# A change to a kernel

A Trainium2 kernel in raw Bass. Each change is traced through the code before it is run; then its result is given, and at the end why.

## The inputs

The reference program's inputs, by name, type and shape:

~~~text
x: float32 [64, 128, 128]
adj: int32 [64, 128, 128]
L0_gnn_a0: float32 [128]
L0_gnn_a1: float32 [128]
L0_gnn_a2: float32 [128]
L0_gnn_a3: float32 [128]
L0_ffn_Wq_pk: float32 [128, 1024]
L0_ffn_pk_keys: float32 [2, 128, 8, 64]
L0_ffn_Wq: float32 [128, 1024]
L0_ffn_keys_table: float32 [131072, 128]
L0_ffn_values_table: float32 [131072, 128]
L0_ffn_Wo: float32 [1024, 128]
L1_gnn_gamma1: float32 [128]
L1_gnn_beta1: float32 [128]
L1_gnn_gamma2: float32 [128]
L1_gnn_beta2: float32 [128]
L1_gnn_W1: float32 [128, 512]
L1_gnn_b1: float32 [512]
L1_gnn_W2: float32 [512, 128]
L1_gnn_b2: float32 [128]
L1_ffn_W_fx: float32 [512, 128]
L1_ffn_b_fx: float32 [512]
L1_ffn_W_x: float32 [512, 128]
L1_ffn_b_x: float32 [512]
L1_ffn_W_slice: float32 [64, 64]
L1_ffn_b_slice: float32 [64]
L1_ffn_temperature: float32 [1, 8, 1, 1]
L1_ffn_hy_in_w: float32 [1168, 512]
L1_ffn_hy_conv_w: float32 [640, 3]
L1_ffn_hy_conv_b: float32 [640]
L1_ffn_hy_dt_bias: float32 [8]
L1_ffn_hy_A_log: float32 [8]
L1_ffn_hy_D: float32 [8]
L1_ffn_hy_fcD_w: float32 [8, 512]
L1_ffn_hy_norm_w: float32 [512]
L1_ffn_hy_out_w: float32 [512, 512]
L1_ffn_out_w: float32 [128, 512]
L1_ffn_out_b: float32 [128]
~~~

## The kernel

This version passes the check below. Parts that the changes do not touch are left out, as marked.

~~~python
from contextlib import ExitStack
import concourse.bass as bass
from concourse import mybir
F32 = mybir.dt.float32
I32 = mybir.dt.int32
U32 = mybir.dt.uint32
ALU = mybir.AluOpType
ACT = mybir.ActivationFunctionType
AX = mybir.AxisListType
B, T, D = 64, 128, 128
HEADS, DK = 8, 64
KEYS, TOPK = 128, 16
ROW = 2 * D
# ... lines 14 to 16 left out
SH, SL, SP_ = 8, 64, 64
DI = SH * SP_
NS = 64
KC = DI // 128
PROJ = 2 * DI + 2 * NS + 2 * SH
XBC, DT = DI, 2 * DI + 2 * NS
EPS = 1e-5
LOWEST = -3.4028235e38
MASKED = -3.0e38
# ... lines 26 to 32 stand in the diff
GROUPS = TOPK // GROUP
RING = 8
# ... lines 35 to 40 stand in the diff
    ("wfx", DI), ("bfx_row", DI), ("bslice_row", SL), ("temp_row", SH), ("inw", KC * PROJ),
    ("convw", 6 * 3), ("convb", 6), ("dtb_row", 2 * SH), ("alog_row", 2 * SH), ("fcd", KC * SH),
    ("dp_row", SH), ("normw", KC), ("hyout", KC * DI), ("outw", KC * D),
]
FACTORS = [("wqpk_t", 16 * D), ("keys_t", 16 * KEYS), ("wx", SH * D), ("bx", SH), ("wslice_t", SL)]
class Tiles:
    pass
def places(table):
    at, found = 0, {}
    for name, width in table:
# ... lines 51 to 56 stand in the diff
load_done const_done fold_row fold_mm fold_out
vector_steps scalar_steps
hand_idx hand_w hand_h2T hand_kv hand_x3
a_x_in a_adj_in a_var a_rstd a_h a_hT_ps a_hT a_hTa a_scores a_alpha a_p a_pT_ps a_pT a_o a_h2
a_h2T_ps a_h2T a_sim_ps a_sims a_wdiff a_wexp
g_vec_used g_pe_used g_diag g_head_ps g_head
c_adj_in c_q_ps c_q c_k_ps c_k c_s_ps c_max c_p c_pn c_pT_ps c_pT c_o_ps c_o c_wo c_var c_rstd
# ... lines 64 to 79 stand in the diff
def over(ap, parts, rows, cols, dim):
    return ap.unsqueeze(dim).broadcast_to([parts, rows, cols])
def lay_out_memory(nc, ctx):
    def sb(name, shape, dtype=F32):
        return ctx.enter_context(nc.sbuf_tensor(name, shape, dtype))
# ... lines 85 to 87 left out
    m.ring = sb("ring", [128, RING, GROUP, ROW])
    m.factors = m.ring[0:64].rearrange("p a b c -> p (a b c)")[:, 0:FACTOR_COLS]
    m.f = {k: m.factors[:, a:b] for k, (a, b) in FACTOR_AT.items()}
    m.wsim = sb("wsim", [128, 16 * KEYS])
    m.wslice = sb("wslice", [128, SH * SL])
    m.lbias = sb("lbias", [128, SH * SL])
    m.ea = sb("ea", [64, 2 * SH])
    m.invt = sb("invt", [128, SH])
    m.ident = sb("ident", [128, 128])
# ... lines 97 to 102 left out
    m.iota = sb("iota", [128, CAND])
# ... lines 104 to 112 left out
    m.w_g = sb("w_g", [128, HEADS * TOPK])
    m.kv_g = sb("kv_g", [128, HEADS, ROW])
    m.kv_c = sb("kv_c", [128, HEADS, ROW])
# ... lines 116 to 130 left out
    m.sims = sb("sims", [128, 16, KEYS])
    m.top = sb("top", [128, 16, TOPK])
    m.topi = sb("topi", [128, 16, TOPK], U32)
    m.idxf = sb("idxf", [128, 2, HEADS, TOPK])
# ... lines 135 to 142 stand in the diff
    m.diag = sb("diag", [128, GROUP, 128])
    m.cadj = sb("cadj", [128, 128], I32)
    m.cbias = sb("cbias", [128, 128])
    m.cq = sb("cq", [128, HEADS, 128])
# ... lines 147 to 172 left out
    m.dz = sb("dz", [128, SH, SL])
    m.dnm = sb("dnm", [128, SH])
    m.dsw = sb("dsw", [128, SH, SL])
    m.dfx = sb("dfx", [128, SH, SP_ + 1])
    m.dden = sb("dden", [64, SH])
    m.dstn = sb("dstn", [64, SH, SP_])
    m.dswT = sb("dswT", [128, KC, 128])
# ... lines 180 to 192 stand in the diff
    m.dMf = sb("dMf", [64, SH, SL + 1])
    m.dMb = sb("dMb", [64, SH, SL + 1])
    m.dxn = sb("dxn", [64, SH, SP_])
    m.dfd = sb("dfd", [64, SH])
# ... lines 197 to 204 left out
    m.A0, m.A1, m.G0 = for_name("A0"), for_name("A1"), for_name("G0")
    m.C0, m.C1 = for_name("C0"), for_name("C1")
    m.D0, m.D1, m.D2 = for_name("D0"), for_name("D1"), for_name("D2")
    return m
def heads4(bank, n=128):
    return bank[:, 0:4 * n].rearrange("p (h n) -> p h n", h=4)
def set_up(nc, m, s, params, factors):
    with nc.Block(no_gpsimd_drain=True) as block:
# ... lines 213 to 242 left out
        def _(act):
            act.wait_ge(s["load_done"], 32)
            act.wait_ge(s["fold_mm"], 1)
            for c, bank in enumerate((m.A0, m.A1, m.C0, m.C1)):
                act.activation(m.wsim[:, 512 * c:512 * (c + 1)], bank[:, :], ACT.Copy).then_inc(s["scalar_steps"], 1)
            act.wait_ge(s["fold_row"], 1)
            act.activation(m.ea[:, :], m.ea[:, :], ACT.Exp).then_inc(s["scalar_steps"], 1)
        @block.tensor
        def _(pe):
# ... lines 252 to 256 left out
            for h in range(SH):
                last = pe.matmul(m.D0[:, SL * h:SL * (h + 1)], m.f["wx"][:, D * h:D * (h + 1)], m.f["wslice_t"],
# ... lines 259 to 261 left out
            for h in range(SH):
                last = pe.matmul(m.D1[:, SL * h:SL * (h + 1)], m.sims[0:64, h, :], m.f["wslice_t"],
# ... lines 264 to 266 left out
        def _(dve):
            chain = Chain(dve, s["vector_steps"])
            def step(instruction):
# ... lines 270 to 276 stand in the diff
            step(dve.memset(m.ones[:, :], 1.0))
            step(dve.tensor_scalar(m.invt[:, :], m.p["temp_row"], TEMP_MIN, None, ALU.max))
            step(dve.reciprocal(m.invt[:, :], m.invt[:, :]))
            for k in range(KC):
                cols = m.p["hyout"][:, DI * k:DI * (k + 1)]
                step(dve.tensor_scalar(cols, cols, m.p["normw"][:, k:k + 1], None, ALU.mult))
            dve.wait_ge(s["const_done"], 2)
            step(dve.tensor_copy(m.identf[:, :], m.ident[0:64, 0:64]))
            step(dve.tensor_copy(m.identb[:, :], m.ident[0:64, 0:64]))
            step(dve.memset(m.identf[:, 0:1], 0.0))
            step(dve.memset(m.identb[:, SL - 1:SL], 0.0))
            step(dve.tensor_copy(m.identrep[:, :, :], over(m.ident[0:64, 0:64], 64, SH, SL, 1)))
            by_head = over(m.invt[:, :], 128, SH, SL, 2)
# ... lines 290 to 292 left out
            step(dve.tensor_tensor(wslice, m.D0[:, :].rearrange("p (h g) -> p h g", h=SH), by_head, ALU.mult))
            step(dve.tensor_tensor(lbias, m.D1[:, :].rearrange("p (h g) -> p h g", h=SH),
                                   over(m.p["bslice_row"], 128, SH, SL, 1), ALU.add))
            step(dve.tensor_tensor(lbias, lbias, by_head, ALU.mult))
def turn(nc, m, s, dram, a=None, g=None, c=None, d=None):
    do_a, do_g, do_c, do_d = a is not None, g is not None, c is not None, d is not None
    p = m.p
# ... lines 300 to 307 stand in the diff
            if do_a:
                sp.dma_start(m.ax[:, :], dram["x"][a]).then_inc(s["a_x_in"], 16)
                sp.dma_start(m.aadj[:, :], dram["adj"][a]).then_inc(s["a_adj_in"], 16)
            if do_c:
# ... lines 312 to 317 left out
        def _(pool):
            if not do_g:
                return
            pool.wait_ge(s["hand_idx"], 1)
# ... lines 322 to 328 stand in the diff
                        out=m.ring[:, n % RING, k, :], out_offset=None, in_=dram["table"],
                        in_offset=bass.IndirectOffsetOnAxis(ap=m.idx_g[:, i:i + 1], axis=0),
                    ).then_inc(s["gathered"][n % RING], 16)
        @block.tensor
        def _(pe):
            def transpose(out, in_, n):
                return pe.transpose(out, in_, m.ident[0:n, 0:n])
            def stage_a(slot):
# ... lines 337 to 351 left out
                if 9 <= slot < 13:
                    k = slot - 9
                    pe.wait_ge(s["a_h2T"], 1)
                    if k >= 2:
                        pe.wait_ge(s["a_sims"], k - 1)
                    pe.matmul((m.A1, m.A0)[k % 2][:, :], m.hand_a[:, 1, :], m.wsim[:, 512 * k:512 * (k + 1)],
# ... lines 358 to 373 stand in the diff
                if k in (1, 2):
                    half = k - 1
                    pe.wait_ge(s["hand_h2T"], 1)
                    bank = heads4((m.C0, m.C1)[half])
                    for j in range(4):
                        h = 4 * half + j
# ... lines 380 to 382 left out
                if k in (3, 4):
                    half = k - 3
                    pe.wait_ge(s["hand_kv"], 1)
                    pe.wait_ge(s["c_q"], half + 1)
                    bank = heads4((m.C0, m.C1)[half])
                    for j in range(4):
                        last = transpose(bank[:, j, :], m.kv_c[:, 4 * half + j, 0:D], 128)
                    last.then_inc(s["c_k_ps"], 1)
                if k in (5, 6):
                    half = k - 5
                    pe.wait_ge(s["c_k"], half + 1)
                    bank = heads4((m.C0, m.C1)[half])
# ... lines 395 to 398 left out
                if k in (8, 9):
                    half = k - 8
# ... lines 401 to 405 left out
                if k in (10, 11):
                    half = k - 10
                    pe.wait_ge(s["c_pT"], half + 1)
# ... lines 409 to 422 left out
                if k in (16, 17):
                    half = k - 16
# ... lines 425 to 427 left out
                if k in (19, 20):
                    half = k - 19
                    pe.wait_ge(s["c_gp"], 1)
# ... lines 431 to 456 left out
            def stage_d(k):
# ... lines 458 to 473 left out
                if k == 6:
# ... lines 475 to 482 left out
                    last.then_inc(s["d_stT_ps"], 1)
                if k == 7:
                    pe.wait_ge(s["d_stT"], 1)
                    pe.wait_ge(s["d_swT"], 1)
                    for j in range(KC):
                        last = pe.matmul(m.D2[0:64, :], m.dstT[:, j, :], inw[:, j, 0:DI],
                                         start=(j == 0), stop=(j == KC - 1))
                    last.then_inc(s["d_z_ps"], 1)
# ... lines 491 to 493 left out
                    last.then_inc(s["d_dt_ps"], 1)
                    for q in range(6):
                        first = XBC + 128 * min(q, 4) + 64 * (q == 5)
                        rows = 128 if q < 4 else 64
                        for j in range(KC):
                            last = pe.matmul(m.D1[0:rows, 64 * q:64 * (q + 1)], inw[:, j, first:first + rows],
                                             m.dstT[:, j, :], start=(j == 0), stop=(j == KC - 1))
                    last.then_inc(s["d_x_ps"], 1)
                if k == 10:
                    pe.wait_ge(s["d_ed"], 1)
                    pe.matmul(m.D1[0:64, :], m.ones[:, :], m.ded[:, 0, :, :], start=True, stop=True)
                    pe.matmul(m.D2[0:64, :], m.ones[:, :], m.ded[:, 1, :, :], start=True, stop=True)\
                        .then_inc(s["d_DA_ps"], 1)
                    pe.wait_ge(s["d_xc"], 1)
                    pe.matmul(m.D0[0:64, 0:SL], m.dxc[0:64, 4, :], m.dxc[0:64, 5, :], start=True, stop=True)\
                        .then_inc(s["d_G_ps"], 1)
                if k == 11:
                    pe.wait_ge(s["d_Gs"], 1)
                    fcd = p["fcd"].rearrange("p (k n) -> p k n", k=KC)
                    for j in range(KC):
                        last = pe.matmul(m.D0[0:64, 0:SH], m.dxc[:, j, :], fcd[:, j, :],
# ... lines 515 to 517 left out
                    for j in range(KC):
                        last = transpose(m.D1[0:64, 128 * j:128 * (j + 1)], m.dxc[:, j, :], 128)
                    last.then_inc(s["d_xn_ps"], 1)
                if k == 12:
                    pe.wait_ge(s["d_xn"], 1)
                    for h in range(SH):
                        cols = slice(SP_ * h, SP_ * (h + 1))
                        pe.matmul(m.D2[0:64, cols], m.dMf[:, h, 0:SL], m.dxn[:, h, :], start=True, stop=False)
                        last = pe.matmul(m.D2[0:64, cols], m.dMb[:, h, 1:SL + 1], m.dxn[:, h, :],
# ... lines 527 to 564 left out
        def _(act):
            steps = Chain(act, s["scalar_steps"])
            def copy(out, in_):
                return act.activation(out, in_, ACT.Copy)
            def rstd(out, mv, ready):
                steps.did(act.activation(out[:, 0:1], mv[:, 1:2], ACT.Ln, bias=m.eps[:, :]))
                steps.ready()
                act.activation(out[:, 1:2], out[:, 0:1], ACT.Exp, scale=-0.5).then_inc(ready, 1)
            def stage_a(slot):
# ... lines 574 to 576 left out
                if slot == 2:
                    act.wait_ge(s["a_hT_ps"], 1)
                    copy(m.ahT[:, :], m.A0[:, 0:128]).then_inc(s["a_hT"], 1)
                if slot == 4:
                    act.wait_ge(s["a_alpha"], 1)
                    act.activation(m.ap[:, :], m.alpha[:, :], ACT.Exp, bias=m.anm[:, 0:1],
                                   accum_out=m.anm[:, 1:2]).then_inc(s["a_p"], 1)
                if slot == 5:
                    act.wait_ge(s["a_pT_ps"], 1)
                    copy(m.apT[:, :], m.A0[:, 0:128]).then_inc(s["a_pT"], 1)
# ... lines 587 to 589 left out
                if slot == 8:
                    act.wait_ge(s["a_h2T_ps"], 1)
                    copy(m.hand_a[:, 1, :], m.A0[:, 0:128]).then_inc(s["a_h2T"], 1)
                if 9 <= slot < 13:
# ... lines 594 to 623 stand in the diff
                last.then_inc(ready, 1)
            def stage_c(k):
                for first, at, ready, out in ((1, s["c_q_ps"], s["c_q"], m.cq), (3, s["c_k_ps"], s["c_k"], m.ck),
                                              (8, s["c_pT_ps"], s["c_pT"], m.cpT), (10, s["c_o_ps"], s["c_o"], m.coT),
                                              (19, s["c_gpT_ps"], s["c_gpT"], m.cpT)):
                    if k in (first, first + 1):
                        half = k - first
                        act.wait_ge(at, half + 1)
# ... lines 632 to 638 stand in the diff
                if k == 15:
                    act.wait_ge(s["c_nT_ps"], 1)
                    act.activation(m.cnT[:, :], m.C1[:, 0:128], ACT.Identity, bias=p["gb_cols"][:, 1:2],
# ... lines 642 to 648 stand in the diff
                if k == 23:
                    act.wait_ge(s["c_n2T_ps"], 1)
                    act.activation(m.cy2T[:, :], m.C1[:, 0:128], ACT.Identity, bias=p["gb_cols"][:, 3:4],
                                   scale=p["gb_cols"][:, 2:3]).then_inc(s["c_y2T"], 1)
                if k == 24:
                    act.wait_ge(s["c_hid_ps"], 1)
                    for f in range(FF):
# ... lines 656 to 661 stand in the diff
                    rstd(m.drstd, m.dmv, s["d_rstd"])
                if k == 2:
                    act.wait_ge(s["d_uT_ps"], 1)
                    copy(m.duT[:, :], m.D0[:, 0:128]).then_inc(s["d_uT"], 1)
                if k == 4:
                    act.wait_ge(s["d_z"], 1)
                    act.activation(m.dsw[:, :, :], m.dz[:, :, :], ACT.Exp).then_inc(s["d_e"], 1)
                if k == 6:
                    act.wait_ge(s["d_swT_ps"], 1)
                    copy(m.dswT[:, :, :], heads4(m.D2)).then_inc(s["d_swT"], 1)
                    act.wait_ge(s["d_stT_ps"], 1)
                    copy(m.dstT[:, :, :], heads4(m.D0, 64)).then_inc(s["d_stT"], 1)
                if k == 7:
                    act.wait_ge(s["d_x_ps"], 1)
                    copy(m.dxp[:, 0:4, 2:SL + 2], heads4(m.D1, 64))
                    copy(m.dxp[0:64, 4:6, 2:SL + 2], m.D1[0:64, 256:384].rearrange("p (a b) -> p a b", a=2))\
                        .then_inc(s["d_xp"], 1)
                if k == 8:
                    act.wait_ge(s["d_dta"], 1)
                    steps.did(act.activation(m.ddta[:, :], m.ddta[:, :], ACT.Exp))
                    steps.ready()
                    act.activation(m.ddta[:, :], m.ddta[:, :], ACT.Ln, bias=m.one[0:64, :]).then_inc(s["d_ln"], 1)
                    act.wait_ge(s["d_xp"], 1)
                    for q in range(6):
                        rows = 128 if q < 4 else 64
                        last = act.activation(m.dxc[0:rows, q, :], m.dxp[0:rows, q, 2:SL + 2], ACT.Identity,
# ... lines 688 to 700 stand in the diff
                if k == 11:
                    act.wait_ge(s["d_xn_ps"], 1)
                    copy(m.dxn[:, :, :], m.D1[0:64, :].rearrange("p (h c) -> p h c", h=SH)).then_inc(s["d_xn"], 1)
                if k == 13:
                    act.wait_ge(s["d_yg"], 1)
                    steps.did(act.activation(m.dsq, m.dyg[:, :, :].rearrange("p h c -> p (h c)"), ACT.Square,
                                             accum_out=m.dss[:, 0:1]))
                    steps.ready()
                    steps.did(act.activation(m.dss[:, 1:2], m.dss[:, 0:1], ACT.Ln, bias=m.eps[0:64, :],
                                             scale=1.0 / DI))
                    steps.ready()
                    act.activation(m.dss[:, 0:1], m.dss[:, 1:2], ACT.Exp, scale=-0.5).then_inc(s["d_rr"], 1)
                if k == 14:
                    act.wait_ge(s["d_ygT_ps"], 1)
                    copy(m.dygT[:, :, :], heads4(m.D0, 64)).then_inc(s["d_ygT"], 1)
                if k == 15:
                    act.wait_ge(s["d_ot_ps"], 1)
                    copy(m.dobd[0:64, :, 0:64], m.D1[0:64, 0:256].rearrange("p (q g) -> p q g", q=KC))
                    copy(m.dobd[64:128, :, 64:128], m.D1[64:128, 0:256].rearrange("p (q g) -> p q g", q=KC))\
                        .then_inc(s["d_obd"], 1)
# ... lines 721 to 726 stand in the diff
                if do_a:
                    stage_a(slot)
                if do_c and slot in c_at:
                    stage_c(c_at[slot])
                if do_d and slot in d_at:
                    stage_d(d_at[slot])
# ... lines 733 to 735 left out
        def _(dve):
            chain = Chain(dve, s["vector_steps"])
            def step(instruction):
                chain.did(instruction)
                chain.ready()
            def moments(x, stats, mv, ready):
                step(dve.bn_stats(stats, x))
# ... lines 743 to 755 stand in the diff
                    x = first[:, :, i0:i0 + rows].unsqueeze(3).broadcast_to([128, HEADS, rows, cols])
                    y = second[:, :, 0:cols].unsqueeze(2).broadcast_to([128, HEADS, rows, cols])
                    if rows == 1:
# ... lines 759 to 765 stand in the diff
                    dve.wait_ge(s["a_x_in"], 16)
                    moments(m.ax[:, :], m.ast[:, :], m.amv[:, :], s["a_var"])
                if slot == 1:
# ... lines 769 to 771 left out
                    for k in range(4):
                        dve.tensor_scalar(m.amask[:, k, :], m.aadj[:, :], float(k + 1), None, ALU.is_equal)
                    step(dve.memset(m.alpha[:, :], NEG_INF / SLOPE))
                if slot == 2:
                    dve.wait_ge(s["a_hT"], 1)
                    for k in range(4):
                        last = dve.tensor_scalar(m.ahTa[:, k, :], m.ahT[:, :], p["a_cols"][:, k:k + 1], None, ALU.mult)
                    last.then_inc(s["a_hTa"], 1)
                if slot == 3:
# ... lines 781 to 783 left out
                    step(dve.scalar_tensor_tensor(out=m.alpha[:, :], in0=m.alpha[:, :], scalar=SLOPE,
                                                  in1=m.alpha[:, :], op0=ALU.mult, op1=ALU.max))
                    dve.tensor_reduce(m.anm[:, 0:1], m.alpha[:, :], AX.X, ALU.max, negate=True).then_inc(s["a_alpha"], 1)
                if slot == 4:
                    dve.wait_ge(s["a_p"], 1)
                    step(dve.reciprocal(m.anm[:, 2:3], m.anm[:, 1:2]))
                if slot == 6:
                    dve.wait_ge(s["a_o"], 1)
                    step(dve.scalar_tensor_tensor(out=m.hand_a[:, 0, :], in0=m.A1[:, 0:128], scalar=m.anm[:, 2:3],
                                                  in1=m.ax[:, :], op0=ALU.mult, op1=ALU.add))
                    moments(m.hand_a[:, 0, :], m.ast[:, :], m.amv[:, :], s["a_var"])
# ... lines 795 to 828 stand in the diff
                    step(dve.tensor_tensor(m.w_a[:, :].rearrange("p (h k) -> p h k", h=HEADS), m.fin[:, :, :],
# ... lines 830 to 836 stand in the diff
                    dve.wait_ge(s["gathered"][n % RING], gathered_by(n))
                for k in (2 * second, 2 * second + 1):
                    i = h * TOPK + r * GROUP + k
                    row, weight, acc = m.ring[:, n % RING, k, :], m.w_g[:, i:i + 1], m.kv_g[:, h, :]
                    if r == 0 and k == 0:
                        if h == 0 and do_c:
                            dve.wait_ge(s["hand_kv"], 1)
                        step(dve.tensor_scalar(acc, row, weight, None, ALU.mult))
                    else:
                        step(dve.scalar_tensor_tensor(out=acc, in0=row, scalar=weight, in1=acc,
                                                      op0=ALU.mult, op1=ALU.add))
                if second:
                    dve.sem_inc(s["g_vec_used"], 1)
            def stage_c(k):
                if k == 0:
                    dve.wait_ge(s["c_adj_in"], 16)
                    step(dve.tensor_scalar(m.cbias[:, :], m.cadj[:, :], 0.0, 1.0, ALU.is_gt, ALU.subtract))
                    step(dve.tensor_scalar(m.cbias[:, :], m.cbias[:, :], -MASKED, None, ALU.mult))
                if k in (5, 6):
                    half = k - 5
                    dve.wait_ge(s["c_s_ps"], half + 1)
# ... lines 858 to 863 left out
                if k == 7:
                    dve.wait_ge(s["c_p"], 1)
                    step(dve.reciprocal(m.crs[:, :], m.csum[:, :]))
                    dve.tensor_tensor(m.catt[:, :, :], m.catt[:, :, :], over(m.crs[:, :], 128, HEADS, 128, 2),
                                      ALU.mult).then_inc(s["c_pn"], 1)
# ... lines 869 to 876 left out
                if k == 14:
# ... lines 878 to 881 left out
                    dve.tensor_tensor(m.cqkv[:, :], m.cqkv[:, :], p["be1_row"], ALU.add).then_inc(s["c_qkv"], 1)
                if k == 15:
                    dve.wait_ge(s["c_nT"], 1)
                    dve.tensor_tensor(m.cqm[:, :, :], over(m.cnT[:, :], 128, GH, 128, 1),
                                      over(m.headmask[:, :], 128, GH, 128, 2), ALU.mult).then_inc(s["c_qm"], 1)
                if k in (16, 17):
                    half = k - 16
                    dve.wait_ge(s["c_g_ps"], half + 1)
                    step(dve.scalar_tensor_tensor(out=m.catt[:, 4 * half:4 * half + 4, :],
                                                  in0=heads4((m.C0, m.C1)[half]), scalar=float(GD) ** -0.5,
                                                  in1=over(m.cbias[:, :], 128, 4, 128, 1),
                                                  op0=ALU.mult, op1=ALU.add))
                if k == 17:
                    dve.tensor_reduce(m.cnm[:, :], m.catt[:, :, :], AX.X, ALU.max, negate=True).then_inc(s["c_gmax"], 1)
                if k == 18:
                    dve.wait_ge(s["c_gp"], 1)
                    step(dve.reciprocal(m.crs[:, :], m.csum[:, :]))
                if k == 21:
                    dve.wait_ge(s["c_go"], 1)
                    step(dve.tensor_tensor(m.cxp[:, :].rearrange("p (h c) -> p h c", h=GH),
                                           m.C0[:, 0:128].rearrange("p (h c) -> p h c", h=GH),
                                           over(m.crs[:, :], 128, GH, GD, 2), ALU.mult))
                    step(dve.tensor_tensor(m.cxp[:, :], m.cxp[:, :], m.cy[:, :], ALU.add))
                    moments(m.cxp[:, :], m.cst[:, :], m.cmv[:, :], s["c_var"])
                if k == 22:
                    dve.wait_ge(s["c_rstd"], 3)
                    normalize(m.cn[:, :], m.cxp[:, :], m.cmv, m.crstd).then_inc(s["c_n2"], 1)
                    step(dve.tensor_tensor(m.cres[:, :], m.cxp[:, :], m.cx2[:, :], ALU.add))
                    step(dve.tensor_tensor(m.cres[:, :], m.cres[:, :], p["b2_row"], ALU.add))
# ... lines 911 to 919 stand in the diff
                if k == 1:
                    dve.wait_ge(s["d_rstd"], 1)
                    normalize(m.du[:, :], m.x3_d[:, :], m.dmv, m.drstd).then_inc(s["d_u"], 1)
                    step(dve.tensor_tensor(m.dres[:, :], m.x3_d[:, :], p["outb_row"], ALU.add))
                if k == 3:
                    dve.wait_ge(s["d_l_ps"], 1)
                    step(dve.tensor_tensor(m.dz[:, :, :].rearrange("p h g -> p (h g)"), m.D1[:, :], m.lbias[:, :],
                                           ALU.add))
                    step(dve.tensor_reduce(m.dnm[:, :], m.dz[:, :, :], AX.X, ALU.max, negate=True))
                    dve.tensor_tensor(m.dz[:, :, :], m.dz[:, :, :], over(m.dnm[:, :], 128, SH, SL, 2),
                                      ALU.add).then_inc(s["d_z"], 1)
                if k == 4:
                    dve.wait_ge(s["d_fx_ps"], 1)
                    dve.tensor_tensor(m.dfx[:, :, 0:SP_], m.D0[:, :].rearrange("p (h c) -> p h c", h=SH),
                                      p["bfx_row"].rearrange("p (h c) -> p h c", h=SH), ALU.add)
                    dve.wait_ge(s["d_e"], 1)
                    step(dve.tensor_reduce(m.dnm[:, :], m.dsw[:, :, :], AX.X, ALU.add))
                    step(dve.reciprocal(m.dnm[:, :], m.dnm[:, :]))
                    dve.tensor_tensor(m.dsw[:, :, :], m.dsw[:, :, :], over(m.dnm[:, :], 128, SH, SL, 2),
                                      ALU.mult).then_inc(s["d_sw"], 1)
                if k == 5:
                    dve.wait_ge(s["d_st_ps"], 1)
                    sums = [bank[0:64, 0:4 * (SP_ + 1)].rearrange("p (h c) -> p h c", h=4) for bank in (m.D0, m.D1)]
                    for half in range(2):
                        step(dve.tensor_scalar(m.dden[:, 4 * half:4 * half + 4], sums[half][:, :, SP_], EPS, None,
                                               ALU.add))
                    step(dve.reciprocal(m.dden[:, :], m.dden[:, :]))
                    for half in range(2):
                        last = dve.tensor_tensor(m.dstn[:, 4 * half:4 * half + 4, :], sums[half][:, :, 0:SP_],
                                                 over(m.dden[:, 4 * half:4 * half + 4], 64, 4, SP_, 2), ALU.mult)
                    last.then_inc(s["d_stn"], 1)
                if k == 7:
                    dve.wait_ge(s["d_dt_ps"], 1)
                    step(dve.tensor_tensor(m.ddt[:, :], m.D0[0:64, 0:2 * SH], p["dtb_row"][0:64], ALU.add))
# ... lines 954 to 961 stand in the diff
                    dve.tensor_tensor(m.ddA[:, :], m.ddt[:, :], m.ea[:, :], ALU.mult).then_inc(s["d_dtA"], 1)
                    dve.wait_ge(s["d_tap"], 1)
                    for tap in (1, 0):
                        for q in range(6):
                            rows = 128 if q < 4 else 64
                            last = dve.scalar_tensor_tensor(
# ... lines 968 to 987 stand in the diff
                    starts = m.identrep[:, :, :].rearrange("p h t -> p (h t)")
                    dve.tensor_tensor_scan(flat[:, 0, :], m.D1[0:64, :], starts, 0.0, ALU.mult, ALU.add)
                    step(dve.tensor_tensor_scan(flat[:, 1, ::-1], m.D2[0:64, ::-1], starts[:, ::-1], 0.0,
                                                ALU.mult, ALU.add))
                    dve.wait_ge(s["d_Gs"], 1)
                    for way in range(2):
                        last = dve.tensor_tensor(m.dL[:, way, :, :], m.dL[:, way, :, :],
                                                 over(m.dG[:, :], 64, SH, SL, 1), ALU.mult)
                    step(last)
                    for way, out in enumerate((m.dMf[:, :, 1:SL + 1], m.dMb[:, :, 0:SL])):
                        last = dve.tensor_tensor(out, m.dL[:, way, :, :],
                                                 over(m.ddt[:, SH * way:SH * (way + 1)], 64, SH, SL, 2), ALU.mult)
                    last.then_inc(s["d_M"], 1)
                if k == 11:
                    dve.wait_ge(s["d_fd_ps"], 1)
                    step(dve.tensor_tensor(m.dfd[:, :], m.D0[0:64, 0:SH], p["dp_row"][0:64], ALU.add))
                if k == 12:
                    dve.wait_ge(s["d_xn"], 1)
                    step(dve.tensor_tensor(m.dyg[:, :, :], m.dxn[:, :, :], over(m.dfd[:, :], 64, SH, SP_, 2), ALU.mult))
# ... lines 1007 to 1012 stand in the diff
                    dve.wait_ge(s["d_rr"], 1)
                    dve.tensor_scalar(m.dyg[:, :, :], m.dyg[:, :, :], m.dss[:, 0:1], None, ALU.mult)\
                        .then_inc(s["d_ygn"], 1)
                if k == 17:
                    dve.wait_ge(s["d_f_ps"], 1)
                    dve.tensor_tensor(m.dout[:, :], m.D0[:, 0:D], m.dres[:, :], ALU.add).then_inc(s["d_out"], 1)
            if do_g:
                dve.tensor_copy(m.idx_g[:, :], m.idx_a[:, :]).then_inc(s["hand_idx"], 1)
                dve.tensor_copy(m.w_g[:, :], m.w_a[:, :]).then_inc(s["hand_w"], 1)
            if do_d:
                step(dve.tensor_copy(m.x3_d[:, :], m.x3_c[:, :]))
            if do_c:
# ... lines 1025 to 1028 left out
            for slot in range(SLOTS):
                if do_a:
                    stage_a(slot)
                if do_c and slot in c_at:
# ... lines 1033 to 1037 left out
def two_layers(nc, x, adj, table, params, factors, out, graphs=B):
    dram = {"x": x, "adj": adj, "table": table, "out": out}
    with ExitStack() as ctx:
        m = lay_out_memory(nc, ctx)
        s = {name: ctx.enter_context(nc.semaphore(name)) for name in SIGNALS}
        s["gathered"] = [ctx.enter_context(nc.semaphore(f"gathered{i}")) for i in range(RING)]
        first, last = s["load_done"].num, s["d_stored"].num
        assert last - first + 1 == len(SIGNALS)
        def again():
            nc.vector.sem_clear(range(first, last + 1))
# ... lines 1048 to 1065 left out
def lay_out_inputs(i):
# ... lines 1067 to 1070 left out
    def rows(v, n=128):
# ... lines 1072 to 1122 left out
~~~

## The check

Each version is built for the chip and then run in the instruction-level simulator with its race detector on. The run must end, and the outputs must be finite and agree with the reference within bounds. A version can fail by a data race, a semaphore race, a deadlock, NaN or inf, wrong values, a read of memory that it has not written, or a refusal by the build. The simulator fills memory that was never written with NaN and refuses most reads of bytes that still belong to an earlier tile.

## Change 1, to the kernel above

~~~diff
--- before.py
+++ after.py
@@ -26,7 +26,8 @@
 NEG_INF = -9000000000000000.0
 SLOPE = 0.2
 TEMP_MIN = 1e-6
-CLAMP = 80.0
+LOG_MAX = 80.0
+EXP_LN = "natural_log_exp_and_others"
 RECTS = [(0, 1, 16), (1, 1, 8), (2, 2, 5), (4, 4, 3), (8, 8, 1)]
 CAND = sum(r * c for _, r, c in RECTS)
 GROUP = 4
@@ -35,6 +36,8 @@
 G_LAG = 3
 SLOTS = 2 * HEADS * GROUPS + G_LAG + 1
 JUNK = 4
+FINAL, FINAL_SLOTS = 36, 5
+VECTOR_HEADS = (0, 4)
 PARAMS = [
     ("a_cols", 4), ("wq", HEADS * D), ("wo", HEADS * D), ("gb_cols", 4), ("b1_cols", FF),
     ("g1_row", D), ("be1_row", D), ("b2_row", D), ("outb_row", D), ("w1", FF * 128), ("w2", FF * D),
@@ -51,6 +54,10 @@
         found[name] = (at, at + width)
         at += width
     return found, at
+TENSOR_HEADS = tuple(h for h in range(HEADS) if h not in VECTOR_HEADS)
+def groups_before(h, r):
+    heads = VECTOR_HEADS if h in VECTOR_HEADS else TENSOR_HEADS
+    return heads.index(h) * GROUPS + r
 PARAM_AT, PARAM_COLS = places(PARAMS)
 FACTOR_AT, FACTOR_COLS = places(FACTORS)
 SIGNALS = """
@@ -64,16 +71,16 @@
 c_n c_nT_ps c_nT c_qkv c_qm c_g_ps c_gsc c_gmax c_gp c_gpT_ps c_gpT c_go c_n2 c_n2T_ps c_y2T
 c_hid_ps c_gelu c_mlp
 d_var d_rstd d_u d_uT_ps d_uT d_l_ps d_z d_e d_fx_ps d_fx d_sw d_st_ps d_stn d_swT_ps d_swT
-d_stT_ps d_stT d_z_ps d_x_ps d_dt_ps d_xp d_dta d_zc d_tap d_ln d_ez d_dtA d_xcl d_dA d_ex d_ed
+d_stT_ps d_stT d_z_ps d_x_ps d_dt_ps d_xp d_dta d_silz d_tap d_ln d_dtA d_conv d_dA d_ed
 d_xc d_DA_ps d_G_ps d_Gs d_M d_xn_ps d_fd_ps d_xn d_y_ps d_yg d_rr d_ygn d_ygT_ps d_ygT d_ot_ps
 d_obd d_R_ps d_R d_f_ps d_out d_stored
 """.split()
 class Chain:
     def __init__(self, engine, semaphore):
         self.engine, self.semaphore, self.n = engine, semaphore, 0
-    def ready(self):
-        if self.n:
-            self.engine.wait_ge(self.semaphore, self.n)
+    def ready(self, behind=0):
+        if self.n > behind:
+            self.engine.wait_ge(self.semaphore, self.n - behind)
     def did(self, instruction):
         self.n += 1
         instruction.then_inc(self.semaphore, 1)
@@ -135,8 +142,8 @@
     m.cs = sb("cs", [128, HEADS, CAND])
     m.ci = sb("ci", [128, HEADS, CAND])
     m.fin = sb("fin", [128, HEADS, TOPK])
-    m.pos = sb("pos", [128, TOPK], U32)
-    m.posf = sb("posf", [128, TOPK])
+    m.pos = sb("pos", [128, 2, TOPK], U32)
+    m.posf = sb("posf", [128, 2, TOPK])
     m.junk = sb("junk", [128, JUNK, CAND])
     m.chosen = sb("chosen", [128, HEADS, TOPK])
     m.wsum = sb("wsum", [128, HEADS])
@@ -180,13 +187,11 @@
     m.dstT = sb("dstT", [128, KC, 64])
     m.dxp = sb("dxp", [128, 6, SL + 2])
     m.dxc = sb("dxc", [128, 6, SL])
-    m.dex = sb("dex", [128, 6, SL])
     m.ddt = sb("ddt", [64, 2 * SH])
     m.ddtm = sb("ddtm", [64, 2 * SH])
     m.ddta = sb("ddta", [64, 2 * SH])
     m.ddA = sb("ddA", [64, 2 * SH])
-    m.dzc = sb("dzc", [64, DI])
-    m.dsilz = m.dzc
+    m.dsilz = sb("dsilz", [64, DI])
     m.ded = sb("ded", [64, 2, SH, SL])
     m.dL = sb("dL", [64, 2, SH, SL])
     m.dG = sb("dG", [64, SL])
@@ -270,7 +275,7 @@
                 chain.did(instruction)
                 chain.ready()
             dve.wait_ge(s["load_done"], 32)
-            dve.tensor_scalar(m.ea[:, :], m.p["alog_row"][0:64], CLAMP, None, ALU.min).then_inc(s["fold_row"], 1)
+            dve.tensor_scalar(m.ea[:, :], m.p["alog_row"][0:64], LOG_MAX, None, ALU.min).then_inc(s["fold_row"], 1)
             dve.tensor_copy(m.sims[0:64, 0:SH, :], over(m.f["bx"], 64, SH, 128, 2)).then_inc(s["fold_out"], 1)
             step(dve.memset(m.eps[:, :], EPS))
             step(dve.memset(m.one[:, :], 1.0))
@@ -300,8 +305,8 @@
     def gathered_by(n):
         per_turn = HEADS * GROUPS // RING
         return (g * per_turn + n // RING + 1) * (16 * GROUP)
-    c_at = {(5 * k) // 2: k for k in range(26)}
-    d_at = {(7 * k) // 2 + 1: k for k in range(18)}
+    c_at = {(9 * k) // 4: k for k in range(26)}
+    d_at = {3 * k + 1: k for k in range(18)}
     with nc.Block(no_gpsimd_drain=True) as block:
         @block.sync
         def _(sp):
@@ -322,7 +327,9 @@
             for n in range(HEADS * GROUPS):
                 h, r = divmod(n, GROUPS)
                 if n >= RING:
-                    pool.wait_ge(s["g_pe_used"] if h % 2 else s["g_vec_used"], (h // 2 - 1) * GROUPS + r + 1)
+                    before = h - RING // GROUPS
+                    used = s["g_vec_used"] if before in VECTOR_HEADS else s["g_pe_used"]
+                    pool.wait_ge(used, groups_before(before, r) + 1)
                 for k in range(GROUP):
                     i = h * TOPK + r * GROUP + k
                     pool.indirect_dma_start(
@@ -358,16 +365,16 @@
                               start=True, stop=True).then_inc(s["a_sim_ps"], 1)
             def stage_g(slot):
                 n, second = divmod(slot - G_LAG, 2)
-                if second or not 0 <= n < HEADS * GROUPS or n // GROUPS % 2 == 0:
+                if second or not 0 <= n < HEADS * GROUPS or n // GROUPS in VECTOR_HEADS:
                     return
                 h, r = divmod(n, GROUPS)
-                turn_of_pe = (h // 2) * GROUPS + r
+                i = TENSOR_HEADS.index(h)
                 pe.wait_ge(s["gathered"][n % RING], gathered_by(n))
-                pe.wait_ge(s["g_diag"], turn_of_pe + 1)
-                if r == 0 and h > 1:
-                    pe.wait_ge(s["g_head"], h // 2)
+                pe.wait_ge(s["g_diag"], groups_before(h, r) + 1)
+                if r == 0 and i >= 2:
+                    pe.wait_ge(s["g_head"], i - 1)
                 for k in range(GROUP):
-                    last = pe.matmul(m.G0[:, 0:ROW], m.diag[:, k, :], m.ring[:, n % RING, k, :],
+                    last = pe.matmul(m.G0[:, ROW * (i % 2):ROW * (i % 2 + 1)], m.diag[:, k, :], m.ring[:, n % RING, k, :],
                                      start=(r == 0 and k == 0), stop=(r == GROUPS - 1 and k == GROUP - 1))
                 last.then_inc(s["g_pe_used"], 1)
             def stage_c(k):
@@ -594,30 +601,31 @@
                     k = slot - 9
                     act.wait_ge(s["a_sim_ps"], k + 1)
                     copy(m.sims[:, 4 * k:4 * k + 4, :], heads4((m.A1, m.A0)[k % 2])).then_inc(s["a_sims"], 1)
-                if slot == 61:
+                if slot == FINAL + HEADS // 2 * FINAL_SLOTS + 1:
                     act.wait_ge(s["a_wdiff"], 1)
                     act.activation(m.fin[:, :, :], m.fin[:, :, :], ACT.Exp).then_inc(s["a_wexp"], 1)
             def stage_g(slot):
                 n, second = divmod(slot - G_LAG, 2)
-                if not 0 <= n < HEADS * GROUPS or n // GROUPS % 2 == 0:
+                if not 0 <= n < HEADS * GROUPS or n // GROUPS in VECTOR_HEADS:
                     return
                 h, r = divmod(n, GROUPS)
-                turn_of_pe = (h // 2) * GROUPS + r
+                before = groups_before(h, r)
                 if not second:
-                    if turn_of_pe == 0:
+                    if before == 0:
                         act.wait_ge(s["hand_w"], 1)
                     else:
-                        act.wait_ge(s["g_pe_used"], turn_of_pe)
+                        act.wait_ge(s["g_pe_used"], before)
                     for k in range(GROUP):
-                        i = h * TOPK + r * GROUP + k
-                        last = act.activation(m.diag[:, k, :], m.ident[:, :], ACT.Copy, scale=m.w_g[:, i:i + 1])
+                        at = h * TOPK + r * GROUP + k
+                        last = act.activation(m.diag[:, k, :], m.ident[:, :], ACT.Copy, scale=m.w_g[:, at:at + 1])
                     last.then_inc(s["g_diag"], 1)
                 elif r == GROUPS - 1:
-                    act.wait_ge(s["g_pe_used"], turn_of_pe + 1)
-                    if h == 1 and do_c:
+                    act.wait_ge(s["g_pe_used"], before + 1)
+                    if before < GROUPS and do_c:
                         act.wait_ge(s["hand_kv"], 1)
-                    copy(m.kv_g[:, h, :], m.G0[:, 0:ROW]).then_inc(s["g_head"], 1)
-            def exps(scale_steps, ready):
+                    half = ROW * (TENSOR_HEADS.index(h) % 2)
+                    copy(m.kv_g[:, h, :], m.G0[:, half:half + ROW]).then_inc(s["g_head"], 1)
+            def exps(ready):
                 for h in range(HEADS):
                     last = act.activation(m.catt[:, h, :], m.catt[:, h, :], ACT.Exp, bias=m.cnm[:, h:h + 1],
                                           accum_out=m.csum[:, h:h + 1])
@@ -632,7 +640,7 @@
                         copy(out[:, 4 * half:4 * half + 4, :], heads4((m.C0, m.C1)[half])).then_inc(ready, 1)
                 if k == 7:
                     act.wait_ge(s["c_max"], 1)
-                    exps(1, s["c_p"])
+                    exps(s["c_p"])
                 if k in (13, 14):
                     act.wait_ge(s["c_var"], k - 12)
                     rstd(m.crstd, m.cmv, s["c_rstd"])
@@ -642,7 +650,7 @@
                                    scale=p["gb_cols"][:, 0:1]).then_inc(s["c_nT"], 1)
                 if k == 18:
                     act.wait_ge(s["c_gmax"], 1)
-                    exps(1, s["c_gp"])
+                    exps(s["c_gp"])
                 if k == 22:
                     act.wait_ge(s["c_var"], 3)
                     rstd(m.crstd, m.cmv, s["c_rstd"])
@@ -656,6 +664,7 @@
                         last = act.activation(m.cgT[:, f, :], m.C0[:, 128 * f:128 * (f + 1)], ACT.Gelu,
                                               bias=p["b1_cols"][:, f:f + 1])
                     last.then_inc(s["c_gelu"], 1)
+                    act.preload_act_table_set(EXP_LN)
             def stage_d(k):
                 if k == 1:
                     act.wait_ge(s["d_var"], 1)
@@ -688,13 +697,13 @@
                                               bias=p["convb"][0:rows, q:q + 1],
                                               scale=p["convw"][0:rows, 3 * q + 2:3 * q + 3])
                     last.then_inc(s["d_tap"], 1)
-                    act.wait_ge(s["d_zc"], 1)
-                    act.activation(m.dzc[:, :], m.dzc[:, :], ACT.Exp, scale=-1.0).then_inc(s["d_ez"], 1)
                 if k == 9:
                     act.wait_ge(s["d_dtA"], 1)
                     act.activation(m.ddA[:, :], m.ddA[:, :], ACT.Exp, scale=-1.0).then_inc(s["d_dA"], 1)
-                    act.wait_ge(s["d_xcl"], 1)
-                    act.activation(m.dex[:, :, :], m.dex[:, :, :], ACT.Exp, scale=-1.0).then_inc(s["d_ex"], 1)
+                    act.activation(m.dsilz[:, :], m.D2[0:64, :], ACT.Silu).then_inc(s["d_silz"], 1)
+                    act.wait_ge(s["d_conv"], 1)
+                    act.activation(m.dxc[:, :, :], m.dxc[:, :, :], ACT.Silu).then_inc(s["d_xc"], 1)
+                    act.preload_act_table_set(EXP_LN)
                 if k == 10:
                     act.wait_ge(s["d_G_ps"], 1)
                     copy(m.dG[:, :], m.D0[0:64, 0:SL]).then_inc(s["d_Gs"], 1)
@@ -721,6 +730,7 @@
                 if k == 16:
                     act.wait_ge(s["d_R_ps"], 1)
                     copy(m.dR[:, :, :], heads4(m.D2)).then_inc(s["d_R"], 1)
+            act.preload_act_table_set(EXP_LN)
             if do_c:
                 copy(m.kv_c[:, :, :], m.kv_g[:, :, :]).then_inc(s["hand_kv"], 1)
             for slot in range(SLOTS):
@@ -743,13 +753,20 @@
                 dve.bn_aggr(mv, stats).then_inc(ready, 1)
             def normalize(out, x, mv, rstd):
                 return dve.tensor_scalar(out, x, mv[:, 0:1], rstd[:, 1:2], ALU.subtract, ALU.mult)
-            def top16(values, n_index, scores):
-                step(dve.max(values[:, 0:8], scores))
-                step(dve.max_index(n_index[:, 0:8], values[:, 0:8], scores))
-                step(dve.match_replace(scores, values[:, 0:8], scores, LOWEST))
-                step(dve.max(values[:, 8:16], scores))
-                step(dve.max_index(n_index[:, 8:16], values[:, 8:16], scores))
-            def pairs(out, first, second, h0, h1):
+            def top16(rows):
+                every = len(rows) - 1
+                for first in (0, 8):
+                    for scores, values, at in rows:
+                        chain.ready(every)
+                        chain.did(dve.max(values[:, first:first + 8], scores))
+                    for scores, values, at in rows:
+                        chain.ready(every)
+                        chain.did(dve.max_index(at[:, first:first + 8], values[:, first:first + 8], scores))
+                    if first == 0:
+                        for scores, values, at in rows:
+                            chain.ready(every)
+                            chain.did(dve.match_replace(scores, values[:, 0:8], scores, LOWEST))
+            def pairs(out, first, second):
                 at = 0
                 for i0, rows, cols in RECTS:
                     o = out[:, :, at:at + rows * cols].rearrange("p h (i j) -> p h i j", i=rows)
@@ -759,7 +776,7 @@
                         o, x, y = o[:, :, 0, :], x[:, :, 0, :], y[:, :, 0, :]
                     if cols == 1:
                         o, x, y = o[:, :, :, 0], x[:, :, :, 0], y[:, :, :, 0]
-                    step(dve.tensor_tensor(o, x, y, ALU.add))
+                    chain.did(dve.tensor_tensor(o, x, y, ALU.add))
                     at += rows * cols
             def stage_a(slot):
                 if slot == 0:
@@ -795,34 +812,43 @@
                 if slot == 7:
                     dve.wait_ge(s["a_rstd"], 2)
                     normalize(m.ah[:, :], m.hand_a[:, 0, :], m.amv, m.arstd).then_inc(s["a_h2"], 1)
-                for i in range(16):
+                for i in range(0, 16, 2):
                     if slot == 13 + (4 * i) // 3:
                         dve.wait_ge(s["a_sims"], i // 4 + 1)
-                        top16(m.top[:, i, :], m.topi[:, i, :], m.sims[:, i, :])
+                        top16([(m.sims[:, j, :], m.top[:, j, :], m.topi[:, j, :]) for j in (i, i + 1)])
+                if slot == 33:
+                    chain.ready()
+                    pairs(m.cs[:, :, :], m.top[:, 0:HEADS, :], m.top[:, HEADS:16, :])
                 if slot == 34:
-                    pairs(m.cs[:, :, :], m.top[:, 0:HEADS, :], m.top[:, HEADS:16, :], 0, 0)
-                if slot == 35:
                     step(dve.tensor_copy(m.idxf[:, :, :, :].rearrange("p a h k -> p (a h) k"), m.topi[:, :, :]))
                     step(dve.scalar_tensor_tensor(out=m.idxf[:, 1, :, :], in0=m.idxf[:, 1, :, :], scalar=float(KEYS),
                                                   in1=m.hoff[:, :, :], op0=ALU.mult, op1=ALU.add))
-                    pairs(m.ci[:, :, :], m.idxf[:, 0, :, :], m.idxf[:, 1, :, :], 0, 0)
-                if 36 <= slot < 36 + 3 * HEADS:
-                    h, part = divmod(slot - 36, 3)
+                    pairs(m.ci[:, :, :], m.idxf[:, 0, :, :], m.idxf[:, 1, :, :])
+                if slot == FINAL - 1:
+                    chain.ready()
+                    chain.did(dve.tensor_copy(m.chosen[:, :, 0], m.ci[:, :, 0]))
+                if FINAL <= slot < FINAL + HEADS // 2 * FINAL_SLOTS:
+                    pair, part = divmod(slot - FINAL, FINAL_SLOTS)
+                    two = (2 * pair, 2 * pair + 1)
                     if part == 0:
-                        top16(m.fin[:, h, :], m.pos[:, :], m.cs[:, h, :])
-                        step(dve.tensor_copy(m.posf[:, :], m.pos[:, :]))
-                    else:
-                        for k in range(8 * part - 8, 8 * part):
-                            step(dve.scalar_tensor_tensor(
-                                out=m.junk[:, k % JUNK, :], in0=m.iota[:, :], scalar=m.posf[:, k:k + 1],
-                                in1=m.ci[:, h, :], op0=ALU.is_equal, op1=ALU.mult,
-                                accum_out=m.chosen[:, h, k:k + 1]))
-                if slot == 60:
+                        chain.ready()
+                        top16([(m.cs[:, h, :], m.fin[:, h, :], m.pos[:, h % 2, :]) for h in two])
+                        chain.ready()
+                        step(dve.tensor_copy(m.posf[:, :, :], m.pos[:, :, :]))
+                    looked_up = [(h, k) for k in range(1, TOPK) for h in two]
+                    for h, k in looked_up[part - 1::FINAL_SLOTS - 1] if part else ():
+                        chain.ready(JUNK - 1)
+                        chain.did(dve.scalar_tensor_tensor(
+                            out=m.junk[:, chain.n % JUNK, :], in0=m.iota[:, :], scalar=m.posf[:, h % 2, k:k + 1],
+                            in1=m.ci[:, h, :], op0=ALU.is_equal, op1=ALU.mult,
+                            accum_out=m.chosen[:, h, k:k + 1]))
+                if slot == FINAL + HEADS // 2 * FINAL_SLOTS:
+                    chain.ready()
                     step(dve.tensor_copy(m.idx_a[:, :], m.chosen[:, :, :].rearrange("p h k -> p (h k)")))
                     step(dve.tensor_copy(m.wsum[:, :], m.fin[:, :, 0]))
                     dve.tensor_tensor(m.fin[:, :, :], m.fin[:, :, :], over(m.wsum[:, :], 128, HEADS, TOPK, 2),
                                       ALU.subtract).then_inc(s["a_wdiff"], 1)
-                if slot == 61:
+                if slot == FINAL + HEADS // 2 * FINAL_SLOTS + 1:
                     dve.wait_ge(s["a_wexp"], 1)
                     step(dve.tensor_reduce(m.wsum[:, :], m.fin[:, :, :], AX.X, ALU.add))
                     step(dve.reciprocal(m.wsum[:, :], m.wsum[:, :]))
@@ -830,7 +856,7 @@
                                            over(m.wsum[:, :], 128, HEADS, TOPK, 2), ALU.mult))
             def stage_g(slot):
                 n, second = divmod(slot - G_LAG, 2)
-                if not 0 <= n < HEADS * GROUPS or n // GROUPS % 2:
+                if not 0 <= n < HEADS * GROUPS or n // GROUPS not in VECTOR_HEADS:
                     return
                 h, r = divmod(n, GROUPS)
                 if not second:
@@ -911,9 +937,6 @@
                 if k == 25:
                     dve.wait_ge(s["c_mlp"], 1)
                     step(dve.tensor_tensor(m.x3_c[:, :], m.C1[:, 0:D], m.cres[:, :], ALU.add))
-            def sigmoid_of(e):
-                step(dve.tensor_scalar(e, e, 1.0, None, ALU.add))
-                step(dve.reciprocal(e, e))
             def stage_d(k):
                 if k == 0:
                     moments(m.x3_d[:, :], m.dst6[:, :], m.dmv[:, :], s["d_var"])
@@ -954,8 +977,6 @@
                     step(dve.tensor_scalar(m.ddtm[:, :], m.ddt[:, :], 0.0, None, ALU.max))
                     dve.scalar_tensor_tensor(out=m.ddta[:, :], in0=m.ddt[:, :], scalar=-1.0, in1=m.ddt[:, :],
                                              op0=ALU.mult, op1=ALU.min).then_inc(s["d_dta"], 1)
-                    dve.wait_ge(s["d_z_ps"], 1)
-                    dve.tensor_scalar(m.dzc[:, :], m.D2[0:64, :], -CLAMP, None, ALU.max).then_inc(s["d_zc"], 1)
                 if k == 8:
                     dve.wait_ge(s["d_ln"], 1)
                     step(dve.tensor_tensor(m.ddt[:, :], m.ddta[:, :], m.ddtm[:, :], ALU.add))
@@ -968,20 +989,15 @@
                                 out=m.dxc[0:rows, q, :], in0=m.dxp[0:rows, q, tap:tap + SL],
                                 scalar=p["convw"][0:rows, 3 * q + tap:3 * q + tap + 1],
                                 in1=m.dxc[0:rows, q, :], op0=ALU.mult, op1=ALU.add)
-                        step(last)
-                    dve.tensor_scalar(m.dex[:, :, :], m.dxc[:, :, :], -CLAMP, None, ALU.max).then_inc(s["d_xcl"], 1)
-                    dve.wait_ge(s["d_ez"], 1)
-                    sigmoid_of(m.dzc[:, :])
-                    step(dve.tensor_tensor(m.dsilz[:, :], m.D2[0:64, :], m.dzc[:, :], ALU.mult))
+                        if tap:
+                            step(last)
+                    last.then_inc(s["d_conv"], 1)
                 if k == 9:
                     dve.wait_ge(s["d_dA"], 1)
                     for way, ident in enumerate((m.identf, m.identb)):
                         last = dve.tensor_tensor(m.ded[:, way, :, :], over(ident[:, :], 64, SH, SL, 1),
                                                  over(m.ddA[:, SH * way:SH * (way + 1)], 64, SH, SL, 2), ALU.mult)
                     last.then_inc(s["d_ed"], 1)
-                    dve.wait_ge(s["d_ex"], 1)
-                    sigmoid_of(m.dex[:, :, :])
-                    dve.tensor_tensor(m.dxc[:, :, :], m.dxc[:, :, :], m.dex[:, :, :], ALU.mult).then_inc(s["d_xc"], 1)
                 if k == 10:
                     dve.wait_ge(s["d_DA_ps"], 1)
                     flat = m.dL[:, :, :, :].rearrange("p w h t -> p w (h t)")
@@ -1007,6 +1023,7 @@
                     dve.wait_ge(s["d_y_ps"], 1)
                     step(dve.tensor_tensor(m.dyg[:, :, :], m.D2[0:64, :].rearrange("p (h c) -> p h c", h=SH),
                                            m.dyg[:, :, :], ALU.add))
+                    dve.wait_ge(s["d_silz"], 1)
                     dve.tensor_tensor(m.dyg[:, :, :], m.dyg[:, :, :],
                                       m.dsilz[:, :].rearrange("p (h c) -> p h c", h=SH), ALU.mult).then_inc(s["d_yg"], 1)
                 if k == 13:
~~~

### Trace

1. Hunks in order.
 - Constants: `CLAMP` becomes `LOG_MAX`; new `EXP_LN`, `FINAL, FINAL_SLOTS = 36, 5`, `VECTOR_HEADS = (0, 4)`, `TENSOR_HEADS`, `groups_before`.
 - Signals: `d_zc d_ez d_xcl d_ex` go; `d_silz d_conv` come. `Chain.ready` takes `behind`.
 - Memory: `pos`, `posf` gain a dimension of 2; `dex` and `dzc` go; `dsilz` gets its own buffer.
 - `c_at`, `d_at` get new strides.
 - Pool: ring reuse waits on `g_vec_used` or `g_pe_used` with new counts.
 - PE `stage_g`: six heads, two halves of G0, `g_head` wait `i - 1`.
 - ACT: slot numbers, `stage_g`, `exps`, table preloads, Silu of D2 into `dsilz`, Silu of `dxc`.
 - DVE: paired `top16`, `pairs` without waits, lookup with lag `JUNK - 1`, `stage_d` k=7, 8, 9 and 12 shortened.

2. Schedule. SLOTS = 2*8*4+3+1 = 68. `c_at` ends at (9*25)//4 = 56, `d_at` at 3*17+1 = 52, and the final lookup runs in slots 36 to 55 with its tail in 56 and 57. All keys are distinct and below 68, and k still rises with the slot, so the order within each family is kept.

3. Ring reuse. RING // GROUPS = 2, so head h waits for head h-2. For n=8 (h=2, r=0), before=0: `g_vec_used` >= 1. For h=3: before=1, `g_pe_used` >= r+1. For h=4: before=2, index 1, >= 4+r+1. For h=6: before=4 is the second vector head, `g_vec_used` >= 4+r+1. For h=7: before=5, index 3, >= 12+r+1. Each count is exactly the group that used that ring slot.

4. Halves of G0. ROW = 256, so the halves cover columns 0 to 255 and 256 to 511, one bank of 512 fp32. The start flag of head i clears the bits of the whole bank, but head i-1 has finished accumulating, and the data stay. Does PE write one half while ACT copies the other, a collision by bank? For i=1 no `g_head` wait stands. ACT copies head 1 at the second slot of r=3 and only then writes the next head's `diag`; PE waits `g_diag` >= `groups_before(h, r) + 1`. That increment belongs to an ACT instruction behind the copy on a strict FIFO queue (the Trainium skill, "PSUM"), the same cover that the single increment on the last of four `diag` writes uses. The copy comes before the matmul.

5. `top16` with two rows, every=1. `max_index` of row 0 waits n-1, which leaves out only `max` of row 1. `match_replace` of row 0 leaves out only `max_index` of row 1. Each dependence is at least two instructions back. The lookup writes `junk[chain.n % 4]` after waiting n-3, so the instruction four back, the last user of that slot, is done. `pos` and `posf` are refilled after `chain.ready()`. `looked_up` has 30 pairs split by stride 4, all covered by parts 1 to 4; k=0 is copied from `ci[:, :, 0]`, the sum of the two largest, which is always the first pair. The values hold.

6. `dxc` Silu. ACT waits `d_conv`, which DVE attaches to the last tap-0 operation. Tap 1 is stepped before tap 0. The Silu covers all 128 partitions of q=4 and 5, of which 64 are written here; the removed `tensor_scalar` on `dxc[:, :, :]` read the same bytes, and their initial fill lies in lines left out. PE k=10 waits `d_xc` before reading `dxc`.

7. `dsilz`: first the producer side. ACT k=9 reads `m.D2[0:64, :]` without `d_z_ps`. PE k=7 issues the D2 matmuls before those of `d_dt_ps` and `d_x_ps`, and ACT waited `d_x_ps` at k=7. Matmuls complete in program order (the Trainium skill, "TensorE: Matmul & The Clock Gate"), so D2 is complete.

8. Next, who overwrites D2. PE k=10 has `pe.wait_ge(s["d_ed"], 1)`, a matmul into D1, then `pe.matmul(m.D2[0:64, :], ...)`. The `d_xc` wait comes after that. Does `d_ed` imply that the Silu has finished reading D2? ACT k=9 issues the Exp of `ddA` with `.then_inc(s["d_dA"], 1)`, and only afterwards the Silu. DVE k=9 waits `d_dA` >= 1, runs two products into `ded`, and increments `d_ed`. So the chain Exp, `d_dA`, `ded`, `d_ed`, PE starts before the Silu in ACT order. DVE waits `d_silz` first at k=12. The removed code read D2 on DVE at k=8, in a `step`, ahead of the `ded` products; that cover left with it.

9. Does another wait close it? PE `stage_d` goes directly from k=7 to k=10. Slots: k=9 is 28, k=10 is 31. With g active, slot 29 gives n=13, h=3, a tensor head: PE waits `g_diag` >= 8+1+1 = 10, which ACT increments after its slot-28 Silu. Such a turn is ordered by that accident. But each stage is optional (`do_g = g is not None`), and d receives `x3_c` from the turn before, so the last graph reaches d in turns where `stage_g` returns on every engine. In a turn with d alone PE has only `d_ed`. The turn list itself is left out, but the None guards show that such turns are meant.

10. Timing in that turn: ACT needs a table switch, about 1.3 µs plus drain, and then about 0.6 µs for 512 elements; DVE needs two fp32 products of 512 elements. The spans are comparable, and no semaphore decides between them.

11. Remaining places. `dsilz` is read at k=12 after `d_silz`; `d_conv` comes from DVE k=8 before ACT k=9 waits, so no cycle. `d_z_ps` is still incremented but no printed wait takes it, which is harmless. Memory shrinks by `dex`.

12. Forecast: one fault found, the PE write of D2 at k=10 against the ACT Silu read of D2 at k=9, unordered in turns without g. It would be met as a data race on PSUM. The remaining doubt is the unseen list of turns.

Verdict before the run: it fails with a data race (chance of passing: 12 in 100).

### Result

The version failed with a data race.

~~~text
PsumBankConflict: PSUM bank conflict (core 0): PE WRITE(D2) and the earlier Activation READ(D2) both use PSUM bank 7, partitions 0-31, and nothing orders them: the earlier instruction is Activation instruction #11593 and engine PE is only synchronized with Activation instructions through #11592.
Prior Instruction I-7562 : ACT Activation out=[dt.float32@dsilz_set:[[512, 64], [1, 512]]] in=[dt.float32@D2_set:[[512, 64], [1, 512]], 0, 1, 0] func=ActivationFunctionType.Silu  update:S[d_silz]++1
Current Instruction I-7405 :  PE Matmult out=[dt.float32@D2_set:[[512, 64], [1, 512]]] in=[dt.float32@ded_set+512:[[1024, 64], [1, 512]], dt.float32@ones_set:[[64, 64], [1, 64]]] start_tensor_calc=True stop_tensor_calc=True tile_size=(64, 64) tile_position=(0, 0)  update:S[d_DA_ps]++1
~~~

## Trying a fix

Step 8 found this fault: Activation #11593 is its Silu, writing `dsilz` from D2 in bank 7, and #11592, the last instruction PE is synchronized with, is the Exp behind `d_dA`. PE's D2 matmul needs a wait on `d_silz`, which counts that Silu's completion.

~~~diff
--- before.py
+++ after.py
@@ -510,4 +510,5 @@
                     pe.wait_ge(s["d_ed"], 1)
                     pe.matmul(m.D1[0:64, :], m.ones[:, :], m.ded[:, 0, :, :], start=True, stop=True)
+                    pe.wait_ge(s["d_silz"], 1)
                     pe.matmul(m.D2[0:64, :], m.ones[:, :], m.ded[:, 1, :, :], start=True, stop=True)\
                         .then_inc(s["d_DA_ps"], 1)
~~~

The wait places the D2 write after the Silu's read in every turn, whether or not stage g runs. `d_silz` rises once per turn, and the existing DVE wait at k=12 takes the same count of 1. The Silu waits for nothing that PE does at k=10, so no cycle forms. No memory is added. A second fault hidden behind this one, in the paired top-16 or the halves of G0, remains possible but looks unlikely. Chance of passing: 87 in 100.

The patched version passed the check.

The run confirms that one wait makes the version pass; it was not run on a chip. The patch cures the fault, since PE's D2 write now follows the completed Silu in any turn with d. The D1 matmul still goes ahead, and only an overlap of Silu and D2 write, which was the fault, is given up. That the count of 1 serves in every turn rests on `again` clearing the signals between turns, and its calls lie in lines left out. No hunk of the change was tested alone.

## Why change 1 failed

The deciding rule is in the Trainium skill ("PSUM"): two engines must not touch one bank and quadrant at once. Before the change, DVE's own read in a `step` at k == 8 put D2's use ahead of `d_ed`.

A chip would be harmed when the two overlap, by a collision error and wrong reads; if the matmul came first, the Silu would read its result instead of z.

The trace in hindsight. The forecast was right, and steps 8 and 9 decided it.

Step 11 has a slip: "Memory shrinks by `dex`". `dex` frees 6*64*4 = 1,536 bytes per partition, but `pos` and `posf` grow by 64 bytes each, so the net is 1,408. Step 5 has another: it calls `ci[:, :, 0]` the sum of the two largest, but `cs` holds that sum, and `ci` holds the index for the same pair. Step 1 has a third: it lists DVE `stage_d` k=12 among the parts shortened, while the diff only adds `dve.wait_ge(s["d_silz"], 1)` there.

Step 9 takes a turn with d alone from the None guards, since the turn list is left out; the message does not name the turn. Its words that `stage_g` returns on every engine have no printed support: the printed `stage_g` bodies do not test `do_g`, and the calls to them are left out. Step 10's timing was not measured. Step 6 leaves the fill of `dxc` to lines left out. The patched version differs by one wait, so the check accepts what steps 3 to 6 closed.

To carry over. When a change moves a PSUM read to another engine, follow the waits ahead of the next matmul into that bank back to the exact instructions that feed them. A wait whose chain starts at an instruction issued before the read on the reader's queue does not cover the read.
